# Splitting the layer-0 gate matmul output across two PSUM banks by stationary row tile, with the matching Vector engine read

A Trainium2 kernel in raw Bass, reviewed for correctness before it was run.

## The reference

~~~python
import numpy as np
import jax
import jax.numpy as jnp
def _softmax(x, axis=-1):
    return jax.nn.softmax(x, axis=axis)
def _gelu(x):
    return jax.nn.gelu(x, approximate=True)
def _silu(x):
    return jax.nn.silu(x)
def _sigmoid(x):
    return jax.nn.sigmoid(x)
def _layernorm(x, axis=-1, eps=1e-05):
    m = jnp.mean(x, axis=axis, keepdims=True)
    v = jnp.var(x, axis=axis, keepdims=True)
    return (x - m) / jnp.sqrt(v + eps)
def _scatter_add(tgt, idx, src, axis=0):
    return tgt.at[idx].add(src)
def _segment_sum(src, seg, n):
    return jax.ops.segment_sum(src, seg, n)
kernel_name = 'mk_gnn_preln_d2_gnn_r64_6a6c5a'
def setup_inputs(seed: int=0):
    np.random.seed(seed)
    _w = jnp.asarray
    def _rec_inputs():
        import jax
        import jax.numpy as jnp
        _gk = jax.random.key(seed)
        x = -0.0007083 + 1.001 * jax.random.normal(jax.random.fold_in(_gk, 1), (100000, 48), jnp.float32)
        src = jax.random.randint(jax.random.fold_in(_gk, 2), (25000,), 0, 100000, jnp.int32)
        dst = jnp.minimum((100000 * jax.random.uniform(jax.random.fold_in(_gk, 3), (25000,)) ** 2.0).astype(jnp.int32), 99999)
        _o = jnp.argsort(dst, stable=True)
        src = src[_o]
        dst = dst[_o]
        edge_attr_40 = jax.random.uniform(jax.random.fold_in(_gk, 13), (25000, 40), jnp.float32, 0.0, 1)
        edge_type_8 = jax.random.randint(jax.random.fold_in(_gk, 15), (25000,), 0, 8, jnp.int32)
        edge_weight = jax.random.uniform(jax.random.fold_in(_gk, 16), (25000,), jnp.float32, 0.0, 6.99999)
        edge_weight1 = jax.random.uniform(jax.random.fold_in(_gk, 17), (25000, 1), jnp.float32, 0.0, 1)
        node_type_119 = jax.random.randint(jax.random.fold_in(_gk, 18), (100000,), 0, 119, jnp.int32)
        node_vec = jax.random.uniform(jax.random.fold_in(_gk, 19), (100000,), jnp.float32, 0.0, 1.49999)
        return (x, src, dst, edge_attr_40, edge_type_8, edge_weight, edge_weight1, node_type_119, node_vec)
    x, src, dst, edge_attr_40, edge_type_8, edge_weight, edge_weight1, node_type_119, node_vec = _rec_inputs()
    def _L0_gnn_setup():
        import jax, jax.numpy as jnp
        import numpy as np
        CUTOFF = 6.0
        LN_EPS = 1e-05
        key = jax.random.key(seed)
        ks = jax.random.split(key, 16)
        N, E, H, R, NEL, G = (50000, 12500, 48, 40, 119, 32)
        inp = {'h': jax.random.normal(ks[0], (N, H), jnp.float32), 'edge_index': jax.random.randint(ks[1], (2, E), 0, N, jnp.int64), 'edge_attr': jax.random.uniform(ks[2], (E, R), jnp.float32), 'distances': jax.random.uniform(ks[3], (E,), jnp.float32) * 7.0, 'atom_z': jax.random.randint(ks[4], (N,), 0, NEL, jnp.int64), 'node_mult': jax.random.uniform(ks[5], (N,), jnp.float32) + 0.5, 'batch': jnp.zeros((N,), jnp.int64), 'W1': jax.random.normal(ks[6], (H, R), jnp.float32) / np.sqrt(R), 'b1': jax.random.normal(ks[7], (H,), jnp.float32) * 0.01, 'W2': jax.random.normal(ks[8], (H, H), jnp.float32) / np.sqrt(H), 'b2': jax.random.normal(ks[9], (H,), jnp.float32) * 0.01, 'emb': jax.random.normal(ks[10], (NEL, G), jnp.float32) * 0.01, 'adaptW': jax.random.normal(ks[11], (G, G), jnp.float32) * 0.01, 'gamma': jnp.ones((H,), jnp.float32), 'beta': jnp.zeros((H,), jnp.float32)}
        return inp
    _L0_gnn_all = _L0_gnn_setup()
    _L0_gnn_in = {k: v for k, v in _L0_gnn_all.items() if k in ('W1', 'b1', 'W2', 'b2', 'emb', 'adaptW', 'gamma', 'beta')}
    del _L0_gnn_all
    def _L1_gnn_setup():
        import jax, jax.numpy as jnp
        import numpy as np
        N_NODES = 50000
        N_EDGES = 25000
        IN_FEAT = 48
        OUT_FEAT = 48
        NUM_RELS = 8
        key = jax.random.key(seed)
        ks = jax.random.split(key, 9)
        s1 = float(np.sqrt(2.0) * np.sqrt(6.0 / (IN_FEAT + IN_FEAT)))
        s2 = float(np.sqrt(2.0) * np.sqrt(6.0 / (IN_FEAT + OUT_FEAT)))
        return {'inputs': jax.random.normal(ks[0], (N_NODES, IN_FEAT), dtype=jnp.float32), 'norm': jax.random.uniform(ks[1], (N_EDGES, 1), dtype=jnp.float32), 'weight1': jax.random.uniform(ks[2], (NUM_RELS, IN_FEAT, IN_FEAT), jnp.float32, -s1, s1), 'weight2': jax.random.uniform(ks[3], (NUM_RELS, IN_FEAT, OUT_FEAT), jnp.float32, -s2, s2), 'bias1': jax.random.normal(ks[4], (IN_FEAT,), dtype=jnp.float32) * 0.1, 'bias2': jax.random.normal(ks[5], (OUT_FEAT,), dtype=jnp.float32) * 0.1, 'src': jax.random.randint(ks[6], (N_EDGES,), 0, N_NODES, dtype=jnp.int64) if jax.config.jax_enable_x64 else jax.random.randint(ks[6], (N_EDGES,), 0, N_NODES).astype(jnp.int32), 'dst': jax.random.randint(ks[7], (N_EDGES,), 0, N_NODES).astype(jnp.int32), 'rel_type': jax.random.randint(ks[8], (N_EDGES,), 0, NUM_RELS).astype(jnp.int32)}
    _L1_gnn_all = _L1_gnn_setup()
    _L1_gnn_in = {k: v for k, v in _L1_gnn_all.items() if k in ('weight1', 'weight2', 'bias1', 'bias2')}
    del _L1_gnn_all
    return {'x': x, 'src': src, 'dst': dst, 'edge_attr_40': edge_attr_40, 'edge_type_8': edge_type_8, 'edge_weight': edge_weight, 'edge_weight1': edge_weight1, 'node_type_119': node_type_119, 'node_vec': node_vec, 'L0_gnn_W1': _L0_gnn_in['W1'], 'L0_gnn_b1': _L0_gnn_in['b1'], 'L0_gnn_W2': _L0_gnn_in['W2'], 'L0_gnn_b2': _L0_gnn_in['b2'], 'L0_gnn_emb': _L0_gnn_in['emb'], 'L0_gnn_adaptW': _L0_gnn_in['adaptW'], 'L0_gnn_gamma': _L0_gnn_in['gamma'], 'L0_gnn_beta': _L0_gnn_in['beta'], 'L1_gnn_weight1': _L1_gnn_in['weight1'], 'L1_gnn_weight2': _L1_gnn_in['weight2'], 'L1_gnn_bias1': _L1_gnn_in['bias1'], 'L1_gnn_bias2': _L1_gnn_in['bias2']}
def reference(x, src, dst, edge_attr_40, edge_type_8, edge_weight, edge_weight1, node_type_119, node_vec, L0_gnn_W1, L0_gnn_b1, L0_gnn_W2, L0_gnn_b2, L0_gnn_emb, L0_gnn_adaptW, L0_gnn_gamma, L0_gnn_beta, L1_gnn_weight1, L1_gnn_weight2, L1_gnn_bias1, L1_gnn_bias2):
    import jax
    import jax.numpy as jnp
    def _L0_gnn_ref(h, edge_index, edge_attr, distances, atom_z, node_mult, batch, W1, b1, W2, b2, emb, adaptW, gamma, beta):
        import jax, jax.numpy as jnp
        import numpy as np
        CUTOFF = 6.0
        LN_EPS = 1e-05
        src, dst = (edge_index[0], edge_index[1])
        N = h.shape[0]
        gate = jax.nn.silu(edge_attr @ W1.T + b1) @ W2.T + b2
        ei = emb[atom_z[src]]
        ej = emb[atom_z[dst]]
        adapt_logit = jnp.sum(ei * (ej @ adaptW.T), axis=-1, keepdims=True)
        gate = gate + adapt_logit
        cw = jnp.where(distances < CUTOFF, 0.5 * (jnp.cos(jnp.pi * distances / CUTOFF) + 1.0), 0.0)
        mj = node_mult[dst]
        msg = gate * h[dst] * (cw * mj)[:, None]
        agg = jax.ops.segment_sum(msg, src, num_segments=N)
        tot = jax.ops.segment_sum(mj, src, num_segments=N)
        agg = agg / jnp.clip(tot, 1e-08, None)[:, None]
        x = h + agg
        mu = jnp.mean(x, axis=-1, keepdims=True)
        var = jnp.mean(jnp.square(x - mu), axis=-1, keepdims=True)
        return (x - mu) / jnp.sqrt(var + LN_EPS) * gamma + beta
    def _L1_gnn_ref(inputs, norm, weight1, weight2, bias1, bias2, src, dst, rel_type):
        import jax, jax.numpy as jnp
        import numpy as np
        N_NODES = 50000
        N_EDGES = 25000
        IN_FEAT = 48
        OUT_FEAT = 48
        NUM_RELS = 8
        h1 = jax.nn.relu(jnp.einsum('ni,rij->nrj', inputs, weight1) + bias1)
        h2 = jnp.einsum('nrj,rjo->nro', h1, weight2)
        msg = h2[src, rel_type] * norm
        agg = jax.ops.segment_sum(msg, dst, num_segments=inputs.shape[0])
        return jax.nn.relu(agg + bias2)
    edge_index = jnp.stack([src, dst])
    batch0 = jnp.zeros((100000,), jnp.int32)
    h = jnp.maximum(_layernorm(x, axis=-1), 0.0)
    x = x + _L0_gnn_ref(h, edge_index, edge_attr_40, edge_weight, node_type_119, node_vec, batch0, L0_gnn_W1, L0_gnn_b1, L0_gnn_W2, L0_gnn_b2, L0_gnn_emb, L0_gnn_adaptW, L0_gnn_gamma, L0_gnn_beta)
    h = jnp.maximum(_layernorm(x, axis=-1), 0.0)
    x = x + _L1_gnn_ref(h, edge_weight1, L1_gnn_weight1, L1_gnn_weight2, L1_gnn_bias1, L1_gnn_bias2, src, dst, edge_type_8)
    return x
_drawn_inputs = setup_inputs
def setup_inputs(seed=0):
    import zlib
    import numpy as np
    out = dict(_drawn_inputs(seed))
    spreads = {'L0_gnn_gamma': (1.0, 0.2), 'L0_gnn_beta': (0.0, 0.1)}
    factors = {'node_vec': 64.0,
     'L0_gnn_b1': 56.771,
     'L0_gnn_b2': 38.141,
     'L0_gnn_emb': 64.0,
     'L0_gnn_adaptW': 64.0,
     'L1_gnn_bias1': 5.931}
    for name, (base, spread) in spreads.items():
        noise = np.random.default_rng([zlib.crc32(name.encode()), seed]).standard_normal(out[name].shape)
        drawn = base * np.exp(spread * noise) if base else spread * noise
        out[name] = jnp.asarray(drawn.astype(out[name].dtype))
    for name, factor in factors.items():
        out[name] = (out[name] * factor).astype(out[name].dtype)
    return out
~~~

## The kernel before

This version failed with a data race:

~~~text
PsumBankConflict: PSUM bank conflict (core 0): PE WRITE(ps_m) and the earlier PE WRITE(ps_m) both use PSUM bank 2, partitions 0-31, and nothing orders them: the earlier instruction is PE instruction #42 and engine PE is only synchronized with PE instructions through #24. PSUM collision: two Tensor Engine matmuls from different row tiles (stationary operands at SBUF partitions 0 and 64, tiling mode 64x128) write the same PSUM bank quadrant (partitions 0-127 and 0-127) without ordering. The PE array runs different row tiles of one tiling mode concurrently; on trn2 this is NRT error 1004 (PSUM_COLLISION) at 4 or more fp32 columns per matmul and silently wrong sums at 1-2 columns. Order the two with a semaphore wait, or put them on different banks. (neuron-cc's scheduler fences such pairs, in a pass concourse does not run; Tile serializes the accesses to each PSUM bank.)
Prior Instruction I-4154 :  PE Matmult out=[dt.float32@ps_m_set+304:[[512, 128], [1, 48]]] in=[dt.float32@w2b_sb_set:[[48, 49], [1, 48]], dt.float32@gate_in_0_set+128:[[256, 49], [1, 128]]] start_tensor_calc=True stop_tensor_calc=True tile_size=(64, 128) tile_position=(0, 0) 
Current Instruction I-4155 :  PE Matmult out=[dt.float32@ps_m_set+352:[[512, 128], [1, 48]]] in=[dt.float32@w2b_sb_set+3072:[[48, 49], [1, 48]], dt.float32@gate_in_0_set+16384:[[256, 49], [1, 128]]] start_tensor_calc=True stop_tensor_calc=True tile_size=(64, 128) tile_position=(64, 0) 
~~~

Parts that the change does not touch are left out, as marked.

~~~python
from contextlib import ExitStack
import concourse.bass as bass
from concourse import mybir
import numpy as np
F32 = mybir.dt.float32
I32 = mybir.dt.int32
BF16 = mybir.dt.bfloat16
ALU = mybir.AluOpType
ACT = mybir.ActivationFunctionType
AX_X = mybir.AxisListType.X
P = 128
N = 100000
E = 25000
H = 48
RAD = 40
NREL = 8
NTYPE = 119
GEMB = 32
CUTOFF = 6.0
EPS = 1e-5
TILES = 4
BE = TILES * P
NBLOCK = -(-E // BE)
COLS = NBLOCK * TILES
NR = 16
NP = NBLOCK * P * NR
NT = NP + TILES * P
NULL = N
assert NULL < NP
TW = H + 2
AW = H + 1
XW = 2 * AW
G = TILES + NR
LO = 2 * P
NHI = NP // LO
assert NHI * LO == NP
CW1 = NREL * H
KC = CW1 // P
OFF = -1.0e30
HALF = 64
PC = NR * H
KEPT = PC + 2 * G
AHEAD = 24
ARRIVE = 8
LAG = 12
T2S = 3
FILLS = 14
FILLN = NT * XW // FILLS
assert FILLN * FILLS == NT * XW and FILLN % P == 0
SLOTS = 4
POOL_SET = 14
CONSTS = 13
# ... lines 53 to 58 left out
WIN = max(place(TILES, 2), place(TILES, TILES))
def build(nc, table, both, xt_in_dram, types, edge_src, edge_dst, src_rows, dst_rows, edge_feat, dist, norm, rel,
          w1t, b1, w2b, embt, adaptt, gamma, beta, rw1, rb1, rw2, rb2, out):
    agg0 = nc.dram_tensor("agg0", [2 * NT, AW], F32).ap()
    agg1 = nc.dram_tensor("agg1", [NT, H], F32).ap()
    kept = nc.dram_tensor("kept", [NBLOCK, P, KEPT], F32).ap()
    x_mid = nc.dram_tensor("x_mid", [NBLOCK, P, PC], F32).ap()
    low = nc.dram_tensor("low", [NBLOCK, BE], BF16).ap()
# ... lines 67 to 72 left out
    with ExitStack() as ctx:
        def sb(name, shape, dt=F32):
            return ctx.enter_context(nc.sbuf_tensor(name, shape, dt))
        def sem(name):
            return ctx.enter_context(nc.semaphore(name))
# ... lines 78 to 139 left out
        ec = sb("ec", [P, TILES, H])
        ecsq = sb("ecsq", [P, TILES, H])
        rstd = sb("rstd", [P, TILES])
        coef = sb("coef", [P, TILES])
        coef_r = sb("coef_r", [P, TILES])
        hdst = sb("hdst", [P, TILES, H])
        onehot = sb("onehot", [P, TILES, NTYPE])
        onehot_t = sb("onehot_t", [NTYPE, BE])
        logit = sb("logit", [P, TILES])
        ahead = sb("ahead", [P, TILES])
        turned = sb("turned", [P, TILES])
        gate_in = pair_of(sb, "gate_in", [P, BE // 2])
        glog = sb("glog", [P, TILES, H])
        raw = sb("raw", [P, TILES, H])
        msum = sb("msum", [P, TILES])
        mmean = sb("mmean", [P, TILES])
        msg = pair_of(sb, "msg", [P, TILES, AW])
        t2 = ring_of(sb, T2S, "t2", [P, G, XW])
        kept_in = ring_of(sb, T2S, "kept_in", [P, TILES * H + KEPT])
        junk_l = t2[0][:, :, :].rearrange("p r w -> p (r w)")
        junk_q = t2[1][:, :, :].rearrange("p r w -> p (r w)")
        asum = sb("asum", [P, TILES])
        amean = sb("amean", [P, TILES])
        ac = sb("ac", [P, TILES, H])
        asq = sb("asq", [P, TILES, H])
        arl = sb("arl", [P, TILES, H])
        avar = sb("avar", [P, TILES])
        arsum = sb("arsum", [P, TILES])
        armean = sb("armean", [P, TILES])
        tot = sb("tot", [P, G])
        rtot = sb("rtot", [P, G])
        ktot = sb("ktot", [P, G])
        u = sb("u", [P, G, H])
        y = sb("y", [P, G, H])
        ysq = sb("ysq", [P, G, H])
        yssq = sb("yssq", [P, G])
        yvar = sb("yvar", [P, G])
        ystd = sb("ystd", [P, G])
        yrstd = sb("yrstd", [P, G])
        ynrm = sb("ynrm", [P, G, H])
        ygam = sb("ygam", [P, G, H])
        x2 = pair_of(sb, "x2", [P, G, H])
        x2b = sb("x2b", [P, TILES, H])
        stat = sb("stat", [P, TILES])
        nmean = sb("nmean", [P, TILES])
        cen = sb("cen", [P, TILES, H])
        sq = sb("sq", [P, TILES, H])
        evar = sb("evar", [P, TILES])
        estd = sb("estd", [P, TILES])
        erstd = sb("erstd", [P, TILES])
        h2 = sb("h2", [P, TILES, HALF])
        h2_t = sb("h2_t", [P, BE // 2])
        hid1 = sb("hid1", [P, KC, 2, BE // 2])
        msg1_t = sb("msg1_t", [P, BE // 2])
        msg1 = sb("msg1", [P, TILES, H])
        ahead1 = sb("ahead1", [P, TILES])
        turned1 = sb("turned1", [P, TILES])
        once1 = pair_of(sb, "once1", [P, TILES], I32)
        sums1 = pair_of(sb, "sums1", [P, TILES, H])
        agg_last = [v[:, 0:NR, :].rearrange("p r h -> p (r h)") for v in (u, y, ysq, ynrm)]
        x_last = [v[:, 0:PC] for v in (kept_out[0], kept_out[1], xt[0], xt[1])]
        x_beta = [v[:, 0:NR, :] for v in x2]
        out_sb = [v[:, :, :].rearrange("p r h -> p (r h)") for v in (rl[0], rl[1], sqd[0], sqd[1])]
        def psum(name, shape):
            return ctx.enter_context(nc.psum_tensor(name, shape, F32))
        ps_t = psum("ps_t", [P, 512])
        ps_q = psum("ps_q", [P, 512])
        ps_m = psum("ps_m", [P, 512])
        ps_s = psum("ps_s", [P, 512])
        ps_k = pair_of(psum, "ps_k", [P, 2, 512])
        ps_c = ps_k[0]
        ps_l = [ps_k[1][:, a, 0:NHI] for a in range(2)]
        ps_h1 = ps_m[:, 0:BE // 2]
        ps_gate = ps_m[:, BE // 2:BE // 2 + TILES * H]
        nodes_in = ring_of(sem, ARRIVE, "nodes_in")
        rows_in = pair_of(sem, "rows_in")
        feat_in = pair_of(sem, "feat_in")
        lows_in = pair_of(sem, "lows_in")
        xt_in = pair_of(sem, "xt_in")
        kept_stored = pair_of(sem, "kept_stored")
        chunk_in = ring_of(sem, T2S, "chunk_in")
        ends_in = ring_of(sem, T2S, "ends_in")
        kept_got = ring_of(sem, T2S, "kept_got")
        x_stored = pair_of(sem, "x_stored")
        last_in = ring_of(sem, SLOTS, "last_in")
        out_stored = ring_of(sem, SLOTS, "out_stored")
        names = ("idx_in consts_in types_in_done src_in_done rw1_in rb1_in wide_set agg1_set low_stored added0 added1 "
                 "pool_set vec_set act_set pe_set keys_set low_set "
                 "low_hot_done low_done zsel_done onehot_done turned_t_done onehot_t_done q_done logit_done "
                 "xsum_done xmean_done ec_done ecsq_done var_e_done var_d_done std_done es_done c_done rl_done sqd_done "
                 "rsum_done rmean_done pc_done same_done turned_done once_done coef_done rstd_done coef_r_done hdst_done "
                 "h1_done gate_in_done gate_done glog_done raw_done msum_done mmean_done msg_done weight_done sums_done "
                 "sums_copied "
                 "asum_done amean_done ac_done asq_done arl_done avar_done arsum_done armean_done astd_done aes_done apc_done "
                 "tot_done rtot_done ktot_done u_done y_done ysq_done yssq_done yvar_done ystd_done yrstd_done ynrm_done "
                 "ygam_done x2_done x2b_done stat_done nmean_done cen_done sq_done evar_done estd_done erstd_done rel_done "
                 "h2_done h2t_done h2t_copied k0_done k1_done k2_done relu0_done relu1_done relu2_done m1_done m1_copied "
                 "m1t_done msg1_done same1_done turned1_done once1_done sums1_done sums1_copied "
                 "x_beta_done out_done").split()
        S = {n: sem(n) for n in names}
        def need(eng, semaphore, value):
            if value > 0:
                eng.wait_ge(semaphore, value)
        def uses(b, slots):
            return b // slots + 1
        blk = ctx.enter_context(nc.Block())
        @blk.sync
        def _(sp):
            def bc(a, n):
                return a.rearrange("(o n) -> o n", o=1).to_broadcast([P, n])
            def load_feat(b):
                need(sp, S["h1_done"], b - 1)
                sp.dma_start(feat[b % 2][:, :], edge_feat[b]).then_inc(feat_in[b % 2], 16)
            def load_rows(b):
                need(sp, S["same_done"], b - 1)
                sp.dma_start(rows[b % 2][:, :], src_rows[b:b + 1, :].to_broadcast([P, BE])).then_inc(rows_in[b % 2], 16)
            def load_lows(b):
                need(sp, S["low_hot_done"], b - 1)
                sp.dma_start(lows[b % 2][:, :], low[b:b + 1, :].to_broadcast([P, BE])).then_inc(lows_in[b % 2], 16)
            def load_xt(c):
                need(sp, S["c_done"], c - 1)
                sp.dma_start(xt[c % 2][0:2 * H, :], xt_in_dram[c]).then_inc(xt_in[c % 2], 16)
            sp.dma_start(dst_all[:, :], edge_dst).then_inc(S["idx_in"], 16)
            sp.dma_start(src_in[:, :], src_rows).then_inc(S["src_in_done"], 16)
            sp.dma_start(src_all[:, :], edge_src).then_inc(S["idx_in"], 16)
            sp.dma_start(types_in[:, :], types).then_inc(S["types_in_done"], 16)
            load_xt(0)
            load_rows(0)
            load_feat(0)
            sp.dma_start(adaptt_sb[:, :], adaptt).then_inc(S["consts_in"], 16)
            sp.dma_start(embt_sb[:, :], embt).then_inc(S["consts_in"], 16)
            sp.dma_start(dist_sb[:, :], dist).then_inc(S["consts_in"], 16)
            sp.dma_start(w1t_sb[:, :], w1t).then_inc(S["consts_in"], 16)
            for h in (0, HALF):
                sp.dma_start(b1_sb[h:h + H, :], b1.rearrange("(n o) -> n o", o=1)).then_inc(S["consts_in"], 16)
                sp.dma_start(w2b_sb[h:h + H + 1, :], w2b).then_inc(S["consts_in"], 16)
            sp.dma_start(gamma_b[:, :], bc(gamma, H)).then_inc(S["consts_in"], 16)
            sp.dma_start(beta_b[:, :], bc(beta, H)).then_inc(S["consts_in"], 16)
            sp.dma_start(rb2_b[:, :], bc(rb2, H)).then_inc(S["consts_in"], 16)
            sp.dma_start(norm_all[:, :], norm).then_inc(S["consts_in"], 16)
            sp.dma_start(rel_all[:, :], rel).then_inc(S["consts_in"], 16)
# ... lines 281 to 318 left out
            def load_rows1(b):
                need(sp, S["same1_done"], b - 1)
                sp.dma_start(rows[b % 2][:, :], dst_rows[b:b + 1, :].to_broadcast([P, BE])).then_inc(rows_in[b % 2], 16)
            for b in range(T2S):
                load_chunk(b)
# ... lines 324 to 343 left out
        def _(pool):
# ... lines 345 to 371 left out
            nc.gpsimd.iota(turn1_all[:, :], pattern=[[0, NBLOCK], [P, TILES]], base=NP, channel_multiplier=1,
                           allow_small_or_imprecise_dtypes=True).then_inc(S["pool_set"], 1)
            nc.gpsimd.memset(gate_in[0][:, :], 1.0).then_inc(S["pool_set"], 1)
            nc.gpsimd.memset(gate_in[1][:, :], 1.0).then_inc(S["pool_set"], 1)
            nc.gpsimd.memset(half_pi[:, :], float(np.pi / 2)).then_inc(S["pool_set"], 1)
            nc.gpsimd.memset(eps[:, :], EPS).then_inc(S["pool_set"], 1)
# ... lines 378 to 447 left out
        def _(pe):
            mm = nc.tensor.matmul
            pe.wait_ge(S["consts_in"], 16 * CONSTS)
            mm(ps_t[0:GEMB, 0:NTYPE], adaptt_sb[:, :], embt_sb[:, :], start=True, stop=True).then_inc(S["pe_set"], 1)
            pe.wait_ge(S["vec_set"], 1)
            mm(ps_q[0:NTYPE, 0:NTYPE], embt_sb[:, :], ada[:, :], start=True, stop=True).then_inc(S["pe_set"], 1)
            pe.wait_ge(S["pool_set"], POOL_SET + 6)
            pe.wait_ge(S["vec_set"], 4)
            def centred(c):
                need(pe, xt_in[c % 2], 16 * uses(c, 2))
                need(pe, S["rl_done"], c)
                need(pe, S["sqd_done"], c)
                for q in range(NR // 2):
                    last = mm(ps_c[:, q // 4, q % 4 * 2 * H:(q % 4 + 1) * 2 * H], xt[c % 2][0:2 * H, q * P:(q + 1) * P], centre[:, :],
                              start=True, stop=True)
                last.then_inc(S["c_done"], 1)
            def lookup(b, t):
                if t == 0:
                    pe.wait_ge(S["low_hot_done"], b + 1)
                need(pe, S["zsel_done"], b * TILES + t - 1)
                mm(ps_l[t % 2], low_hot[:, 0, t * P:(t + 1) * P], types_lo[:, 0, :], start=True, stop=False)
                mm(ps_l[t % 2], low_hot[:, 1, t * P:(t + 1) * P], types_lo[:, 1, :], start=False,
                   stop=True).then_inc(S["low_done"], 1)
            def h1(b):
                pe.wait_ge(feat_in[b % 2], 16 * uses(b, 2))
                need(pe, S["gate_in_done"], b)
                for h in range(2):
                    last = mm(ps_h1[HALF * h:HALF * h + H, :], w1t_sb[:, :], feat[b % 2][:, h * (BE // 2):(h + 1) * (BE // 2)],
                              start=True, stop=True)
                last.then_inc(S["h1_done"], 1)
            def sums_within(w, width, kept_same, m):
                for t in range(TILES):
                    a = t - t % w
                    for v in range(t, a + w):
                        at = place(v, w) + (t - a) * P
                        last = mm(ps_s[:, t * width:(t + 1) * width], kept_same[:, at:at + P], m[:, v, :],
                                  start=(v == t), stop=(v == a + w - 1))
                return last
            def sums0(b):
                pe.wait_ge(S["msg_done"], b + 1)
                pe.wait_ge(S["weight_done"], b + 1)
                pe.wait_ge(S["same_done"], b + 1)
                need(pe, S["sums_copied"], b)
                sums_within(window0(b), AW, same[b % 2], msg[b % 2]).then_inc(S["sums_done"], 1)
            h1(0)
            for t in range(TILES):
                lookup(0, t)
            centred(0)
            for b in range(NBLOCK):
                pe.wait_ge(S["onehot_done"], b + 1)
                need(pe, S["onehot_t_done"], b)
                for t in range(TILES):
                    last = nc.tensor.transpose(ps_t[0:NTYPE, t * P:(t + 1) * P], onehot[:, t, :], ident[:, :])
                last.then_inc(S["turned_t_done"], 1)
                if b > 0:
                    sums0(b - 1)
                if b + 1 < NBLOCK:
                    lookup(b + 1, 0)
                    lookup(b + 1, 1)
                pe.wait_ge(S["onehot_t_done"], b + 1)
                need(pe, S["logit_done"], b)
                for t in range(TILES):
                    last = mm(ps_q[:, t * NTYPE:(t + 1) * NTYPE], onehot_t[:, t * P:(t + 1) * P], q_sb[:, :], start=True, stop=True)
                last.then_inc(S["q_done"], 1)
                if b + 1 < NBLOCK:
                    centred(b + 1)
                pe.wait_ge(S["gate_in_done"], b + 1)
                need(pe, S["glog_done"], b)
                for t in range(TILES):
                    h = HALF * (t // 2)
                    last = mm(ps_gate[:, t * H:(t + 1) * H], gate_in[b % 2][h:h + H + 1, t % 2 * P:(t % 2 + 1) * P],
                              w2b_sb[h:h + H + 1, :], start=True, stop=True)
                last.then_inc(S["gate_done"], 1)
                if b + 1 < NBLOCK:
                    h1(b + 1)
                    lookup(b + 1, 2)
                    lookup(b + 1, 3)
            sums0(NBLOCK - 1)
            pe.wait_ge(S["rw1_in"], 3 * 16)
            pe.wait_ge(S["rb1_in"], 2 * 16 * NREL)
            for b in range(2, NBLOCK + 3):
                e, f = b - 2, b - 3
                if e < NBLOCK:
                    pe.wait_ge(S["rel_done"], e + 1)
                    pe.wait_ge(S["h2_done"], e + 1)
                    need(pe, S["h2t_copied"], e)
                    for q in range(TILES // 2):
                        last = nc.tensor.transpose(ps_t[:, q * P:(q + 1) * P],
                                                   h2[:, 2 * q:2 * q + 2, :].rearrange("p t w -> p (t w)"), ident[:, :])
                    last.then_inc(S["h2t_done"], 1)
                if f >= 0:
                    pe.wait_ge(S["m1_copied"], f + 1)
                    need(pe, S["msg1_done"], f)
                    for t in range(TILES // 2):
                        last = nc.tensor.transpose(ps_q[:, t * P:(t + 1) * P], msg1_t[:, t * P:(t + 1) * P], ident[:, :])
                    last.then_inc(S["m1t_done"], 1)
                if e < NBLOCK:
                    pe.wait_ge(S["h2t_copied"], e + 1)
                    for k in range(KC):
                        if k == 0:
                            need(pe, S["relu2_done"], e)
                        if k == 1:
                            need(pe, S["relu1_done"], e)
                        if k == 2:
                            pe.wait_ge(S["relu0_done"], e + 1)
                        for h in range(2):
                            last = mm(ps_k[k % 2][:, h, 0:BE // 2], rw1_sb[HALF * h:HALF * h + H + NREL, k * P:(k + 1) * P],
                                      h2_t[HALF * h:HALF * h + H + NREL, :], start=True, stop=True)
                        last.then_inc(S[f"k{k}_done"], 1)
                if f >= 0:
                    pe.wait_ge(S["same1_done"], f + 1)
                    pe.wait_ge(S["msg1_done"], f + 1)
                    need(pe, S["sums1_copied"], f)
                    sums_within(window1(f), H, same[f % 2], msg1).then_inc(S["sums1_done"], 1)
                if e < NBLOCK:
                    need(pe, S["m1_copied"], e)
                    for k in range(KC):
                        pe.wait_ge(S[f"relu{k}_done"], e + 1)
                        for h in range(2):
                            last = mm(ps_m[HALF * h:HALF * (h + 1), 0:BE // 2], rw2_sb[:, k, :], hid1[:, k, h, :],
                                      start=(k == 0), stop=(k == KC - 1))
                    last.then_inc(S["m1_done"], 1)
        @blk.scalar
        def _(act):
            A = nc.scalar.activation
            for f in range(FILLS):
                act.dma_start(fill_to[f], fill_from[f]).then_inc(S["wide_set"], 16)
            act.wait_ge(S["pool_set"], POOL_SET)
            act.wait_ge(S["vec_set"], 5)
            A(cw_b[:, :], cw_a[:, :], ACT.Sin, bias=half_pi[:, :], scale=-float(np.pi) / CUTOFF).then_inc(S["act_set"], 1)
            act.wait_ge(S["consts_in"], 16 * CONSTS)
            def hidden(c):
                s = c % 2
                act.wait_ge(S["c_done"], c + 1)
                need(act, S["pc_done"], c - 1)
                need(act, S["var_d_done"], c - 1)
                A(sqd[s][:, :, :].rearrange("p (h r) f -> p h (r f)", h=2), ps_c[:, :, 0:NR // 2 * H], ACT.Square).then_inc(S["sqd_done"], 1)
                A(rl[s][:, :, :].rearrange("p (h r) f -> p h (r f)", h=2), ps_c[:, :, 0:NR // 2 * H], ACT.Relu).then_inc(S["rl_done"], 1)
            def gate_hidden(b):
                act.wait_ge(S["h1_done"], b + 1)
                need(act, S["gate_done"], b - 1)
                for h in (0, HALF):
                    last = A(gate_in[b % 2][h:h + H, :], ps_h1[h:h + H, :], ACT.Silu, bias=b1_sb[h:h + H, :], scale=1.0)
                last.then_inc(S["gate_in_done"], 1)
            def sums0_copy(b):
                act.wait_ge(S["sums_done"], b + 1)
                need(act, S["added0"], 16 * TILES * (b - LAG + 1))
                nc.scalar.copy(sums[b % LAG][:, :, :].rearrange("p t w -> p (t w)"), ps_s[:, 0:TILES * AW]).then_inc(S["sums_copied"], 1)
            gate_hidden(0)
            hidden(0)
# ... lines 598 to 618 left out
            for b in range(-1, NBLOCK + 3):
# ... lines 620 to 625 left out
                if 0 <= g:
                    act.wait_ge(S["m1t_done"], g + 1)
                    need(act, S["sums1_done"], g)
                    for t in range(TILES):
                        c = g * TILES + t
                        last = A(msg1[:, t, :], ps_q[:, t * HALF:t * HALF + H], ACT.Copy, scale=norm_all[:, c:c + 1])
                    last.then_inc(S["msg1_done"], 1)
                if a < NBLOCK:
                    act.wait_ge(S["ac_done"], a + 1)
# ... lines 635 to 655 left out
                if 0 <= g:
                    act.wait_ge(S["sums1_done"], g + 1)
                    need(act, S["added1"], 16 * TILES * (g - 1))
                    nc.scalar.copy(sums1[g % 2][:, :, :].rearrange("p t w -> p (t w)"), ps_s[:, 0:TILES * H]).then_inc(S["sums1_copied"], 1)
                if a < NBLOCK:
                    act.wait_ge(S["avar_done"], a + 1)
# ... lines 662 to 672 left out
                if 0 <= f < NBLOCK:
                    act.wait_ge(S["m1_done"], f + 1)
                    need(act, S["m1t_done"], f)
                    nc.scalar.copy(msg1_t[:, :], ps_m[:, 0:BE // 2]).then_inc(S["m1_copied"], 1)
            for b in range(NBLOCK):
                s = b % SLOTS
# ... lines 679 to 681 left out
        def _(dve):
            V = nc.vector
            def cols(a, n):
                return a.unsqueeze(2).to_broadcast([P, a.shape[1], n])
            def each(a, n):
                return a.unsqueeze(1).to_broadcast([P, n, a.shape[1]])
            dve.wait_ge(S["src_in_done"], 16)
            V.tensor_scalar(low_int[:, :], src_in[:, :], LO - 1, None, ALU.bitwise_and).then_inc(S["low_set"], 1)
# ... lines 690 to 713 left out
            def low_masks(b):
                dve.wait_ge(lows_in[b % 2], 16 * uses(b, 2))
                need(dve, S["low_done"], b * TILES)
                for k in range(2):
                    last = V.tensor_scalar(low_hot[:, k, :], lows[b % 2][:, :], iota_lo[:, k:k + 1], None, ALU.is_equal)
                last.then_inc(S["low_hot_done"], 1)
            def type_of(b, t):
                c = b * TILES + t
# ... lines 722 to 735 left out
            def same_up_to(b, w, keys, counts):
                for t in range(TILES):
                    n = P * (t % w + 1)
                    at = place(t, w)
                    first = (t - t % w) * P
                    last = V.scalar_tensor_tensor(out=same[b % 2][:, at:at + n], in0=rows[b % 2][:, first:first + n],
                                                  scalar=keys[:, b * TILES + t:b * TILES + t + 1], in1=upto[:, BE - n:BE],
                                                  op0=ALU.is_equal, op1=ALU.mult, accum_out=counts[:, t:t + 1])
                return last
            for b in range(NBLOCK):
                s = b % 2
                at = b * TILES
                node = nodes[b % AHEAD]
                if b + 1 < NBLOCK:
                    low_masks(b + 1)
                dve.wait_ge(nodes_in[b % ARRIVE], 16 * TILES * uses(b, ARRIVE))
                need(dve, S["turned_t_done"], b)
                V.tensor_tensor(onehot[:, :, :], each(iota_type[:, :], TILES),
                                node[:, :, H + 1:H + 2].bitcast(I32).to_broadcast([P, TILES, NTYPE]),
                                ALU.is_equal).then_inc(S["onehot_done"], 1)
                V.tensor_reduce(xsum[:, :], node[:, :, 0:H], AX_X, ALU.add).then_inc(S["xsum_done"], 1)
                dve.wait_ge(S["sqd_done"], b + 1)
                need(dve, S["std_done"], b)
                V.tensor_reduce(var[:, TILES:G], sqd[s][:, :, :], AX_X, ALU.add).then_inc(S["var_d_done"], 1)
                dve.wait_ge(S["xsum_done"], b + 1)
                V.tensor_scalar(xmean[:, :], xsum[:, :], -1.0 / H, None, ALU.mult).then_inc(S["xmean_done"], 1)
                dve.wait_ge(rows_in[s], 16 * uses(b, 2))
                need(dve, S["sums_done"], b - 1)
                same_up_to(b, window0(b), src_all, ahead).then_inc(S["same_done"], 1)
                dve.wait_ge(S["xmean_done"], b + 1)
                need(dve, S["ecsq_done"], b)
                V.tensor_tensor(ec[:, :, :], node[:, :, 0:H], cols(xmean[:, :], H), ALU.add).then_inc(S["ec_done"], 1)
                if b + 1 < NBLOCK:
                    type_of(b + 1, 0)
                    type_of(b + 1, 1)
                dve.wait_ge(S["rl_done"], b + 1)
                V.tensor_reduce(rsum[:, :], rl[s][:, :, :], AX_X, ALU.add).then_inc(S["rsum_done"], 1)
                dve.wait_ge(S["ecsq_done"], b + 1)
                V.tensor_reduce(var[:, 0:TILES], ecsq[:, :, :], AX_X, ALU.add).then_inc(S["var_e_done"], 1)
                dve.wait_ge(S["rsum_done"], b + 1)
                V.tensor_scalar(rmean[:, :], rsum[:, :], -1.0 / H, None, ALU.mult).then_inc(S["rmean_done"], 1)
                dve.wait_ge(S["same_done"], b + 1)
                V.scalar_tensor_tensor(out=turned[:, :], in0=ahead[:, :], scalar=1.0, in1=turn0_all[:, at:at + TILES], op0=ALU.is_gt,
                                       op1=ALU.mult).then_inc(S["turned_done"], 1)
                V.tensor_tensor(coef[:, :], node[:, :, H:H + 1].rearrange("p t o -> p (t o)"), cw_all[:, at:at + TILES],
                                ALU.mult).then_inc(S["coef_done"], 1)
                dve.wait_ge(S["rmean_done"], b + 1)
                need(dve, kept_stored[s], 16 * (b // 2))
                V.tensor_tensor(kept_out[s][:, 0:PC].rearrange("p (r f) -> p r f", r=NR), rl[s][:, :, :], cols(rmean[:, :], H),
                                ALU.add).then_inc(S["pc_done"], 1)
                dve.wait_ge(S["turned_done"], b + 1)
                need(dve, S["added0"], 16 * TILES * (b - LAG + 1))
                V.tensor_tensor(once[b % LAG][:, :], key_all[:, at:at + TILES], turned[:, :], ALU.add).then_inc(S["once_done"], 1)
                dve.wait_ge(S["var_d_done"], b + 1)
                dve.wait_ge(S["var_e_done"], b + 1)
                V.tensor_scalar(kept_out[s][:, PC + G:KEPT], var[:, :], EPS / H, EPS * EPS, ALU.mult, ALU.add).then_inc(S["es_done"], 1)
                if b + 1 < NBLOCK:
                    type_of(b + 1, 2)
                    type_of(b + 1, 3)
                dve.wait_ge(S["std_done"], b + 1)
                V.reciprocal(rstd[:, :], kept_out[s][:, PC:PC + TILES]).then_inc(S["rstd_done"], 1)
                dve.wait_ge(S["q_done"], b + 1)
                dve.wait_ge(S["zsel_done"], (b + 1) * TILES)
                for t in range(TILES):
                    last = V.scalar_tensor_tensor(out=junk_q[:, t * NTYPE:(t + 1) * NTYPE], in0=iota_type[:, :], scalar=zs_all[:, at + t:at + t + 1],
                                                  in1=ps_q[:, t * NTYPE:(t + 1) * NTYPE], op0=ALU.is_equal, op1=ALU.mult,
                                                  accum_out=logit[:, t:t + 1])
                last.then_inc(S["logit_done"], 1)
                dve.wait_ge(S["rstd_done"], b + 1)
                dve.wait_ge(S["coef_done"], b + 1)
                V.tensor_tensor(coef_r[:, :], coef[:, :], rstd[:, :], ALU.mult).then_inc(S["coef_r_done"], 1)
                dve.wait_ge(S["logit_done"], b + 1)
                dve.wait_ge(S["gate_done"], b + 1)
                V.tensor_tensor(glog[:, :, :], ps_gate.rearrange("p (t h) -> p t h", t=TILES), cols(logit[:, :], H),
                                ALU.add).then_inc(S["glog_done"], 1)
                dve.wait_ge(S["coef_r_done"], b + 1)
                V.scalar_tensor_tensor(out=hdst[:, :, :], in0=ec[:, :, :], scalar=0.0, in1=cols(coef_r[:, :], H), op0=ALU.max,
                                       op1=ALU.mult).then_inc(S["hdst_done"], 1)
                dve.wait_ge(S["hdst_done"], b + 1)
                dve.wait_ge(S["glog_done"], b + 1)
                V.tensor_tensor(raw[:, :, :], glog[:, :, :], hdst[:, :, :], ALU.mult).then_inc(S["raw_done"], 1)
                dve.wait_ge(S["raw_done"], b + 1)
                V.tensor_reduce(msum[:, :], raw[:, :, :], AX_X, ALU.add).then_inc(S["msum_done"], 1)
                dve.wait_ge(S["msum_done"], b + 1)
                V.tensor_scalar(mmean[:, :], msum[:, :], -1.0 / H, None, ALU.mult).then_inc(S["mmean_done"], 1)
                dve.wait_ge(S["mmean_done"], b + 1)
                need(dve, S["sums_done"], b - 1)
                V.tensor_tensor(msg[s][:, :, 0:H], raw[:, :, :], cols(mmean[:, :], H), ALU.add).then_inc(S["msg_done"], 1)
            S2 = TILES * H
            ST, ES = S2 + PC, S2 + PC + G
            for b in range(-1, NBLOCK + 2):
                a, e, d = b + 1, b - 1, b - 2
                yes = 0 <= b < NBLOCK
                on = t2[b % T2S]
                on_a = t2[a % T2S]
                kin = kept_in[b % T2S]
                kin_a = kept_in[a % T2S]
                if yes:
                    dve.wait_ge(chunk_in[b % T2S], 16 * uses(b, T2S))
                    V.tensor_scalar(tot[:, :], on[:, :, XW - 1:XW].rearrange("p r o -> p (r o)"), 1e-8, None, ALU.max).then_inc(S["tot_done"], 1)
                if a < NBLOCK:
                    dve.wait_ge(ends_in[a % T2S], 16 * TILES * uses(a, T2S))
                    V.tensor_reduce(asum[:, :], on_a[:, 0:TILES, 0:H], AX_X, ALU.add).then_inc(S["asum_done"], 1)
                if yes:
                    dve.wait_ge(S["tot_done"], b + 1)
                    V.reciprocal(rtot[:, :], tot[:, :]).then_inc(S["rtot_done"], 1)
                if 0 <= e < NBLOCK:
                    dve.wait_ge(S["x2b_done"], e + 1)
                    V.tensor_reduce(stat[:, :], x2b[:, :, :], AX_X, ALU.add).then_inc(S["stat_done"], 1)
                if a < NBLOCK:
                    dve.wait_ge(S["asum_done"], a + 1)
                    V.tensor_scalar(amean[:, :], asum[:, :], -1.0 / H, None, ALU.mult).then_inc(S["amean_done"], 1)
                if yes:
                    dve.wait_ge(S["rtot_done"], b + 1)
                    dve.wait_ge(kept_got[b % T2S], 16 * uses(b, T2S))
                    dve.wait_ge(S["astd_done"], b + 1)
                    V.tensor_tensor(ktot[:, :], rtot[:, :], kin[:, ST:ST + G], ALU.mult).then_inc(S["ktot_done"], 1)
                if 0 <= e < NBLOCK:
                    dve.wait_ge(S["stat_done"], e + 1)
                    V.tensor_scalar(nmean[:, :], stat[:, :], -1.0 / H, None, ALU.mult).then_inc(S["nmean_done"], 1)
                if a < NBLOCK:
                    dve.wait_ge(S["amean_done"], a + 1)
                    need(dve, S["arl_done"], a)
                    V.tensor_tensor(ac[:, :, :], on_a[:, 0:TILES, 0:H], cols(amean[:, :], H), ALU.add).then_inc(S["ac_done"], 1)
                if yes:
                    dve.wait_ge(S["ktot_done"], b + 1)
                    V.tensor_tensor(u[:, :, :], on[:, :, AW:AW + H], cols(ktot[:, :], H), ALU.mult).then_inc(S["u_done"], 1)
                if 0 <= e < NBLOCK:
                    dve.wait_ge(S["nmean_done"], e + 1)
                    V.tensor_tensor(cen[:, :, :], x2b[:, :, :], cols(nmean[:, :], H), ALU.add).then_inc(S["cen_done"], 1)
                    need(dve, S["h2t_done"], e)
                    V.tensor_tensor(h2[:, :, H:H + NREL], each(iota_rel[:, :], TILES),
                                    rel_all[:, e * TILES:(e + 1) * TILES].unsqueeze(2).to_broadcast([P, TILES, NREL]),
                                    ALU.is_equal).then_inc(S["rel_done"], 1)
                if yes:
                    dve.wait_ge(S["u_done"], b + 1)
                    dve.wait_ge(S["apc_done"], b + 1)
                    need(dve, S["ysq_done"], b)
                    V.tensor_tensor(y[:, :, :], u[:, :, :], kin[:, 0:S2 + PC].rearrange("p (r f) -> p r f", f=H), ALU.add).then_inc(S["y_done"], 1)
                if 0 <= d:
                    dve.wait_ge(rows_in[d % 2], 16 * (uses(NBLOCK - 1 - d % 2, 2) + uses(d, 2)))
# ... lines 877 to 907 left out
                if a < NBLOCK:
                    dve.wait_ge(S["armean_done"], a + 1)
                    V.tensor_tensor(kin_a[:, 0:S2].rearrange("p (t f) -> p t f", f=H), arl[:, :, :], cols(armean[:, :], H),
                                    ALU.add).then_inc(S["apc_done"], 1)
                if 0 <= e < NBLOCK:
# ... lines 913 to 918 left out
                if 0 <= e < NBLOCK:
                    dve.wait_ge(S["erstd_done"], e + 1)
                    V.scalar_tensor_tensor(out=h2[:, :, 0:H], in0=cen[:, :, :], scalar=0.0, in1=cols(erstd[:, :], H), op0=ALU.max,
                                           op1=ALU.mult).then_inc(S["h2_done"], 1)
                if yes:
                    dve.wait_ge(S["ystd_done"], b + 1)
                    V.reciprocal(yrstd[:, :], ystd[:, :]).then_inc(S["yrstd_done"], 1)
                    dve.wait_ge(S["yrstd_done"], b + 1)
                    V.tensor_tensor(ynrm[:, :, :], y[:, :, :], cols(yrstd[:, :], H), ALU.mult).then_inc(S["ynrm_done"], 1)
                    dve.wait_ge(S["ynrm_done"], b + 1)
                    V.tensor_tensor(ygam[:, :, :], ynrm[:, :, :], each(gamma_b[:, :], G), ALU.mult).then_inc(S["ygam_done"], 1)
# ... lines 930 to 944 left out
def kernel(**inputs):
# ... lines 946 to 995 left out
    for name, v in arrays.items():
        v = np.ascontiguousarray(v)
        given[f"in_{name}"] = v
        aps.append(nc.dram_tensor(f"in_{name}", v.shape, mybir.dt.from_np(v.dtype), kind="ExternalInput").ap())
    out = nc.dram_tensor("out_0", (NP, H), F32, kind="ExternalOutput").ap()
# ... lines 1001 to 1004 left out
~~~

## The change

The four gate matmuls of a block use stationary operands at partitions 0 and 64, so they run on two row tiles, and those two tiles must not write the same PSUM bank without ordering. The two single-bank tensors `ps_m` and `ps_s` become one two-bank tensor `ps_ms`, and `ps_gate` becomes a view over columns 256-351 of both banks. Tiles 0-1 go to the first bank and tiles 2-3 to the second, with no extra PSUM used. The Vector add that forms `glog` reads both banks through a four-dimensional view.

~~~diff
--- before.py
+++ after.py
@@ -203,15 +203,16 @@
         def psum(name, shape):
             return ctx.enter_context(nc.psum_tensor(name, shape, F32))
         ps_t = psum("ps_t", [P, 512])
         ps_q = psum("ps_q", [P, 512])
-        ps_m = psum("ps_m", [P, 512])
-        ps_s = psum("ps_s", [P, 512])
+        ps_ms = psum("ps_ms", [P, 2, 512])
+        ps_m = ps_ms[:, 0, :]
+        ps_s = ps_ms[:, 1, :]
         ps_k = pair_of(psum, "ps_k", [P, 2, 512])
         ps_c = ps_k[0]
         ps_l = [ps_k[1][:, a, 0:NHI] for a in range(2)]
         ps_h1 = ps_m[:, 0:BE // 2]
-        ps_gate = ps_m[:, BE // 2:BE // 2 + TILES * H]
+        ps_gate = ps_ms[:, :, BE // 2:BE // 2 + 2 * H]
         nodes_in = ring_of(sem, ARRIVE, "nodes_in")
         rows_in = pair_of(sem, "rows_in")
         feat_in = pair_of(sem, "feat_in")
         lows_in = pair_of(sem, "lows_in")
@@ -514,9 +515,9 @@
                 pe.wait_ge(S["gate_in_done"], b + 1)
                 need(pe, S["glog_done"], b)
                 for t in range(TILES):
                     h = HALF * (t // 2)
-                    last = mm(ps_gate[:, t * H:(t + 1) * H], gate_in[b % 2][h:h + H + 1, t % 2 * P:(t % 2 + 1) * P],
+                    last = mm(ps_gate[:, t // 2, t % 2 * H:(t % 2 + 1) * H], gate_in[b % 2][h:h + H + 1, t % 2 * P:(t % 2 + 1) * P],
                               w2b_sb[h:h + H + 1, :], start=True, stop=True)
                 last.then_inc(S["gate_done"], 1)
                 if b + 1 < NBLOCK:
                     h1(b + 1)
@@ -805,9 +806,10 @@
                 dve.wait_ge(S["coef_done"], b + 1)
                 V.tensor_tensor(coef_r[:, :], coef[:, :], rstd[:, :], ALU.mult).then_inc(S["coef_r_done"], 1)
                 dve.wait_ge(S["logit_done"], b + 1)
                 dve.wait_ge(S["gate_done"], b + 1)
-                V.tensor_tensor(glog[:, :, :], ps_gate.rearrange("p (t h) -> p t h", t=TILES), cols(logit[:, :], H),
+                V.tensor_tensor(glog[:, :, :].rearrange("p (g t) h -> p g t h", g=2), ps_gate.rearrange("p g (t h) -> p g t h", h=H),
+                                logit[:, :].rearrange("p (g t) -> p g t", g=2).unsqueeze(3).to_broadcast([P, 2, 2, H]),
                                 ALU.add).then_inc(S["glog_done"], 1)
                 dve.wait_ge(S["coef_r_done"], b + 1)
                 V.scalar_tensor_tensor(out=hdst[:, :, :], in0=ec[:, :, :], scalar=0.0, in1=cols(coef_r[:, :], H), op0=ALU.max,
                                        op1=ALU.mult).then_inc(S["hdst_done"], 1)
~~~

## The check

The check is the build for the chip, then a run in the instruction-level simulator with its race detector on. The run must end, and the outputs must be finite and agree with the reference within bounds. The ways it can end:

A. it passes
B. a data race: two accesses to the same memory (SBUF, PSUM or DRAM) that nothing orders, a PSUM bank conflict among them
C. a semaphore race: a wait that different increments can meet, or an increment or clear that is not ordered with a wait and can change what the wait sees
D. deadlock or hang: instructions wait on each other for ever, whether the build finds the cycle, the simulator stops, or the run times out
E. NaN or inf turns up in an output or on the way
F. wrong values: finite, but they differ from the reference by more than the check allows
G. a read of memory that was never written or still holds another tile's data, or an access out of bounds
H. the build refuses the kernel: no space, an operand or instruction that the hardware rules do not allow, or a check of the builder such as low-precision accumulation
I. the chip stops the program with an error

## The review, before the run

**The reported fault.** Row tile 0 (t = 0, 1) now writes bank 2 (`ps_ms[:, 0]`) and row tile 64 (t = 2, 3) writes bank 3 (`ps_ms[:, 1]`). The reported pair t=1/t=2 is on different banks, so that collision is gone. The other 64-row pair, the phase-2 `ps_k[k % 2][:, h, ...]` matmuls, already separates h by bank.

**Bank 2: h1 against glog (least trust).** `ps_h1` is columns 0-255 of bank 2 and half of `ps_gate` is columns 256-351 of the same bank.
- After gate(b), PE goes straight to `h1(b + 1)`. Its waits are `feat_in` and `need(pe, S["gate_in_done"], b)`, which here means `gate_in_done >= b+1`.
- Gate(b) already waited for that same value, so it says nothing about `glog`. The `feat_in` load is a prefetch whose shown wait is only an older `h1_done`.
- On the Vector side, `glog` waits for `logit_done` and `gate_done >= b+1`, neither of which covers h1(b+1).
- PE's only wait on `glog_done` is `need(pe, S["glog_done"], b)` before the gate matmuls, and it guards block b-1.

With b = 0, PE writes h1(1) to partitions 0-47 and 64-111 of bank 2 while DVE reads partitions 0-127 of bank 2 for glog(0). All four quadrants are shared and nothing orders the two.

The columns are disjoint, but the Trainium skill's PSUM page says that two engines on one bank and quadrant collide even at disjoint columns. The earlier tool message also named bank and partitions for disjoint columns (304 and 352). This pair existed before the change, but the old run stopped at gate(0), ahead of h1(1), so it was never tested. ACT's `gate_hidden(b+1)` read of bank 2 has the same gap against glog(b).

**Bank 3: new sharing.** `ps_s` holds sums in columns 0-195, and the gate uses columns 256-351, so no bytes overlap.
- sums0(b) waits for `msg_done >= b+1`, which follows glog(b): safe.
- Gate(b) against ACT's `sums0_copy(b-1)` is doubtful. Gate(b) has no wait on `sums_copied >= b`; that wait comes only in the next `sums0`.
- `gate_in_done >= b+1` helps only if ACT runs the copy before `gate_hidden(b)`. gate_hidden(0) runs before the loop, and sums0(b-1) is issued one PE trip after h1(b), so the reverse order is likely. The ACT loop is not shown. This would first arise at b = 1.

**Checked and found safe.**
- Accumulation bits: `start=True` in the gate clears bits over bank 3, but every sums group in `sums_within` is closed by then in PE program order. Data are not cleared.
- PSUM space: 1 + 1 + 2 + 4 = 8 banks, as before.
- Indexing: `ps_gate[:, t // 2, t % 2 * H:...]` gives [128, 48] within one bank.
- The Vector add: tile index is 2g+t in `glog`, `ps_gate` and `logit` alike, so the values match the old flat layout. Each operand has three free dimensions (2, 2, 48), within the 3-D patterns of a tensor_tensor, and only one input is in PSUM.
- A read over two banks in one instruction already occurs for `ps_c`.
- `ps_m` and `ps_s` are now access patterns rather than handles; every visible use only slices them.
- Phase 2: `ps_m` is guarded by `m1_copied` and `ps_s` by `sums1_copied`, unchanged.
- Semaphores: no increment or wait changed, so there is no new deadlock or count mismatch.
- Uninitialised reads: every `ps_gate` column is written before `gate_done`, and the ones row of `gate_in` is memset.
- Numerics: same operands, dtype and order of sums.

**What would fix it.** h1(b+1) needs a wait for `glog_done >= b+1`, or its own bank. Gate(b) needs `sums_copied >= b`.

Chances: A 9%, B 85%, C 1%, D 1%, E 0.5%, F 1%, G 0.5%, H 2%, I 0%.
Forecast: B.

## The result

The version failed with a data race.

~~~text
PsumBankConflict: PSUM bank conflict (core 0): DVE READ(ps_ms) and the earlier Activation READ(ps_ms) both use PSUM bank 2, partitions 0-31, and nothing orders them: the earlier instruction is Activation instruction #26 and engine DVE is only synchronized with Activation instructions through #25. Two engines may not access one 2048-byte PSUM bank within the same 32-partition quadrant at the same time, reads included and whether or not their bytes overlap (here partitions 0-47 on Activation and 0-127 on DVE): the bank is one single-ported RAM per partition and the hardware does not arbitrate. On trn2 the NEFF runs to completion and NRT reports TRAINIUM_NC_ERROR_TYPE_PSUM_COLLISION (NRT_EXEC_COMPLETED_WITH_ERR, code 1004), a colliding read can return corrupted data and a colliding Activation or DVE write is mostly dropped; measured for every pairing of a PE write, an Activation read or write and a DVE read or write in one block, clean across quadrants and across banks. Order the two with a semaphore wait, or put them on different banks. (neuron-cc's scheduler fences such pairs, in a pass concourse does not run; Tile serializes the accesses to each PSUM bank.)
Prior Instruction I-8853 : ACT Activation wait:S[h1_done]>=2 out=[dt.float32@gate_in_1_set:[[256, 48], [1, 256]]] in=[dt.float32@ps_ms_set:[[1024, 48], [1, 256]], dt.float32@b1_sb_set:[[1, 48], [1, 1]], 1, 0] func=ActivationFunctionType.Silu 
Current Instruction I-12280 : DVE TensorTensor wait:S[gate_done]>=1 out=[dt.float32@glog_set:[[192, 128], [1, 192]]] in=[dt.float32@ps_ms_set+256:[[1024, 128], [512, 2], [1, 96]], dt.float32@logit_set:[[4, 128], [1, 4], [0, 48]]] op=AluOpType.add  update:S[glog_done]++1
~~~

## The repair

A later version passed the same check. Against the failing version:

~~~diff
--- before.py
+++ after.py
@@ -198,26 +198,25 @@
         sums1 = pair_of(sb, "sums1", [P, TILES, H])
         agg_last = [v[:, 0:NR, :].rearrange("p r h -> p (r h)") for v in (u, y, ysq, ynrm)]
         x_last = [v[:, 0:PC] for v in (kept_out[0], kept_out[1], xt[0], xt[1])]
         x_beta = [v[:, 0:NR, :] for v in x2]
         out_sb = [v[:, :, :].rearrange("p r h -> p (r h)") for v in (rl[0], rl[1], sqd[0], sqd[1])]
         def psum(name, shape):
             return ctx.enter_context(nc.psum_tensor(name, shape, F32))
         ps_t = psum("ps_t", [P, 512])
         ps_q = psum("ps_q", [P, 512])
-        ps_ms = psum("ps_ms", [P, 2, 512])
-        ps_m = ps_ms[:, 0, :]
-        ps_s = ps_ms[:, 1, :]
+        ps_m = psum("ps_m", [P, 512])
+        ps_s = psum("ps_s", [P, 512])
         ps_k = pair_of(psum, "ps_k", [P, 2, 512])
         ps_c = ps_k[0]
         ps_l = [ps_k[1][:, a, 0:NHI] for a in range(2)]
         ps_h1 = ps_m[:, 0:BE // 2]
-        ps_gate = ps_ms[:, :, BE // 2:BE // 2 + 2 * H]
+        ps_gate = ps_k[1][:, :, NHI:NHI + 2 * H]
         nodes_in = ring_of(sem, ARRIVE, "nodes_in")
         rows_in = pair_of(sem, "rows_in")
         feat_in = pair_of(sem, "feat_in")
         lows_in = pair_of(sem, "lows_in")
         xt_in = pair_of(sem, "xt_in")
         kept_stored = pair_of(sem, "kept_stored")
         chunk_in = ring_of(sem, T2S, "chunk_in")
         ends_in = ring_of(sem, T2S, "ends_in")
         kept_got = ring_of(sem, T2S, "kept_got")
@@ -445,33 +444,34 @@
                     gather_wide(b + lead, 2)
                     gather_wide(b + lead, 3)
             pool.wait_ge(S["added1"], 16 * COLS)
         @blk.tensor
         def _(pe):
             mm = nc.tensor.matmul
             pe.wait_ge(S["consts_in"], 16 * CONSTS)
             mm(ps_t[0:GEMB, 0:NTYPE], adaptt_sb[:, :], embt_sb[:, :], start=True, stop=True).then_inc(S["pe_set"], 1)
             pe.wait_ge(S["vec_set"], 1)
-            mm(ps_q[0:NTYPE, 0:NTYPE], embt_sb[:, :], ada[:, :], start=True, stop=True).then_inc(S["pe_set"], 1)
+            mm(ps_q[0:NTYPE, 0:NTYPE], ada[:, :], embt_sb[:, :], start=True, stop=True).then_inc(S["pe_set"], 1)
             pe.wait_ge(S["pool_set"], POOL_SET + 6)
             pe.wait_ge(S["vec_set"], 4)
             def centred(c):
                 need(pe, xt_in[c % 2], 16 * uses(c, 2))
                 need(pe, S["rl_done"], c)
                 need(pe, S["sqd_done"], c)
                 for q in range(NR // 2):
                     last = mm(ps_c[:, q // 4, q % 4 * 2 * H:(q % 4 + 1) * 2 * H], xt[c % 2][0:2 * H, q * P:(q + 1) * P], centre[:, :],
                               start=True, stop=True)
                 last.then_inc(S["c_done"], 1)
             def lookup(b, t):
                 if t == 0:
                     pe.wait_ge(S["low_hot_done"], b + 1)
                 need(pe, S["zsel_done"], b * TILES + t - 1)
+                need(pe, S["glog_done"], b - 1)
                 mm(ps_l[t % 2], low_hot[:, 0, t * P:(t + 1) * P], types_lo[:, 0, :], start=True, stop=False)
                 mm(ps_l[t % 2], low_hot[:, 1, t * P:(t + 1) * P], types_lo[:, 1, :], start=False,
                    stop=True).then_inc(S["low_done"], 1)
             def h1(b):
                 pe.wait_ge(feat_in[b % 2], 16 * uses(b, 2))
                 need(pe, S["gate_in_done"], b)
                 for h in range(2):
                     last = mm(ps_h1[HALF * h:HALF * h + H, :], w1t_sb[:, :], feat[b % 2][:, h * (BE // 2):(h + 1) * (BE // 2)],
                               start=True, stop=True)
@@ -506,29 +506,29 @@
                     lookup(b + 1, 0)
                     lookup(b + 1, 1)
                 pe.wait_ge(S["onehot_t_done"], b + 1)
                 need(pe, S["logit_done"], b)
                 for t in range(TILES):
                     last = mm(ps_q[:, t * NTYPE:(t + 1) * NTYPE], onehot_t[:, t * P:(t + 1) * P], q_sb[:, :], start=True, stop=True)
                 last.then_inc(S["q_done"], 1)
                 if b + 1 < NBLOCK:
                     centred(b + 1)
+                if b + 1 < NBLOCK:
+                    lookup(b + 1, 2)
+                    lookup(b + 1, 3)
+                    h1(b + 1)
                 pe.wait_ge(S["gate_in_done"], b + 1)
-                need(pe, S["glog_done"], b)
+                pe.wait_ge(S["zsel_done"], TILES * min(b + 2, NBLOCK))
                 for t in range(TILES):
                     h = HALF * (t // 2)
                     last = mm(ps_gate[:, t // 2, t % 2 * H:(t % 2 + 1) * H], gate_in[b % 2][h:h + H + 1, t % 2 * P:(t % 2 + 1) * P],
                               w2b_sb[h:h + H + 1, :], start=True, stop=True)
                 last.then_inc(S["gate_done"], 1)
-                if b + 1 < NBLOCK:
-                    h1(b + 1)
-                    lookup(b + 1, 2)
-                    lookup(b + 1, 3)
             sums0(NBLOCK - 1)
             pe.wait_ge(S["rw1_in"], 3 * 16)
             pe.wait_ge(S["rb1_in"], 2 * 16 * NREL)
             for b in range(2, NBLOCK + 3):
                 e, f = b - 2, b - 3
                 if e < NBLOCK:
                     pe.wait_ge(S["rel_done"], e + 1)
                     pe.wait_ge(S["h2_done"], e + 1)
                     need(pe, S["h2t_copied"], e)
~~~

## Which parts matter

Each of these was run through the same check:

- the repair without its part at lines 207 to 209 (from `ps_ms = psum("ps_ms", [P, 2, 512])`) of the failing version: passed the check
- the repair without its part at lines 469 to 469 (from `mm(ps_l[t % 2], low_hot[:, 0, t * P:(t + 1) * P], types_lo[:, 0, :], s`) of the failing version: passed the check
- only the part of the repair at lines 214 to 214 (from `ps_gate = ps_ms[:, :, BE // 2:BE // 2 + 2 * H]`) of the failing version: failed with a data race ("PsumBankConflict: PSUM bank conflict (core 0): PE WRITE(ps_k_1) and the earlier DVE READ(ps_k_1) both use PSUM bank 6, partitions 0-31, and nothing orders them: the earlier instruction is DVE instruction #35 and engine PE is only synchronized with DVE instructions through #26. Two engines may not access one 2048-byte PSUM bank within the same 32-partition quadrant at the same time, reads included and whether or not their bytes overlap (here partitions 0-127 on DVE and 0-127 on PE): the bank is one single-ported RAM per partition and the hardware does not")
- only the part of the repair at lines 515 to 516 (from `pe.wait_ge(S["gate_in_done"], b + 1)`) of the failing version: failed with a data race ("PsumBankConflict: PSUM bank conflict (core 0): PE WRITE(ps_ms) and the earlier Activation READ(ps_ms) both use PSUM bank 2, partitions 0-31, and nothing orders them: the earlier instruction is Activation instruction #26 and engine PE is only synchronized with Activation instructions through #22. Two engines may not access one 2048-byte PSUM bank within the same 32-partition quadrant at the same time, reads included and whether or not their bytes overlap (here partitions 0-47 on Activation and 0-127 on PE): the bank is one single-ported RAM per partition ")
- only the part of the repair at lines 522 to 525 (from `if b + 1 < NBLOCK:`) of the failing version: deadlocked ("DeadlockException: Deadlock detected! / simulate(): machine quiescent with 10 timeline(s) still parked — deadlock: /   core 0 I-11784: parked on SemWait { wait: SyncWait { sync_type: semaphore, id: 155, ant_name: Some("low_done"), wait_mode: sem_ge_imm, wait_value: Some(7), wait_reg: None }, receive_overhead_ns: 7 }")
- the repair without its part at lines 454 to 454 (from `mm(ps_q[0:NTYPE, 0:NTYPE], embt_sb[:, :], ada[:, :], start=True, stop=`) of the failing version: gave wrong values ("output 0 (100000, 48): relative error 2.602e-01 (under 2e-2 is asked for); farthest at (32888, 22): 7.1506028175354 for -7.9654765129089355")

## Why

**The fault.** The change moved half of `ps_gate` to bank 3 but left the other half beside `ps_h1` in bank 2: `ps_h1 = ps_m[:, 0:BE // 2]` and columns 256-351 of `ps_ms[:, 0]`. Two engines read that bank with nothing between them.

- The earlier instruction waits `S[h1_done]>=2` and writes `gate_in_1`. In `gate_hidden(b)` the wait is b + 1, so b = 1: ScalarE reads h1(1) on partitions 0-47.
- The later instruction waits `S[gate_done]>=1`, so it is glog(0): VectorE reads 128 partitions of banks 2 and 3.

After gate(0), PE issues `h1(1)`, then `lookup(1, 2)` and `lookup(1, 3)`. ScalarE may start `gate_hidden(1)` once `h1_done` is 2; its other wait, `need(act, S["gate_done"], b - 1)`, is zero here. glog(0) waits for `logit_done` and `gate_done`, and no visible wait makes VectorE follow `gate_hidden(1)`. The message agrees: DVE is synchronized with Activation through #25, and the read is #26.

The PE write of h1(1) is a different matter. VectorE runs `type_of(1, 2)` and `type_of(1, 3)` before glog(0). The deadlocked run shows a waiter on `low_done` 7, which is lookup(1,2) (four lookups of block 0, then the third of block 1). So h1(1) precedes glog(0), and of these two accesses the ScalarE read is the loose one. The body of `type_of` is left out, so this is inferred.

**The repair.** `ps_gate = ps_k[1][:, :, NHI:NHI + 2 * H]` leaves h1 and its ScalarE reader alone in bank 2 during layer 0. That is a true cure for the reported pair, but it puts the gate in the lookup banks 6 and 7. Alone it raced: a PE write against a VectorE read in bank 6. This fits gate(0) against the `type_of(1, 0)` read; the instructions are not printed.

The block at 515-516 handles that. The lookups of block b + 1 now come before gate(b), and `pe.wait_ge(S["zsel_done"], TILES * min(b + 2, NBLOCK))` holds gate(b) until their reads are over. The move is necessary: with lookups 2 and 3 still after the gate, that wait could not be met.

- Alone, this block puts h1(1) ahead of gate(0) in bank 2, and a 128-partition PE write races ScalarE #26.
- Removing the old calls at 522-525 belongs with it. Alone, that removal leaves lookup(1,2) unissued and deadlocks on `low_done` 7.

The three parts work together. No run drops just one of them.

**What has nothing to do with the race.**
- Lines 207-209, the return to separate `ps_m` and `ps_s`: the repair passes without them.
- The added `need(pe, S["glog_done"], b - 1)` in `lookup`: passes without it. `sums0(b - 2)` already waits for `msg_done`, which follows that glog. The same chain makes the removed `need(pe, S["glog_done"], b)` before the gate redundant.
- The swap at 454 cures a second, hidden fault. A matmul gives lhsT.T @ rhs, so the old order made q[i, j] = emb_i · (W emb_j), reading `adaptt` as the transpose of adaptW and `ada` as a copy of the first product (both are set in lines left out). Rows are picked by `onehot`, built from the `node` rows that also feed `hdst`; columns are picked by `zs_all`, the source type. The reference needs W applied to the destination embedding, so q was transposed. Without the swap the repair gives relative error 2.602e-01.

**Not settled.** Whether gate(b) in bank 3 also raced `sums0_copy(b - 1)`; the ScalarE loop is partly left out, and the repair removes the sharing. Whether moving `h1(b + 1)` ahead of the gate was needed is not run.

## On a chip

Yes, if the two reads overlap in time: the Trainium skill's PSUM page measured ScalarE-read against VectorE-read on one bank and quadrant raising `PSUM_COLLISION`, disjoint columns included, with colliding readers mostly getting wrong data. How often they would overlap in this kernel is not shown. The transposed q matrix would give wrong values on a chip as well, by the matmul definition and the run without that swap.

## The review in hindsight

The letter and the bank were right. The deciding step was to see that `ps_h1` and half of `ps_gate` still share bank 2 and that `glog_done` guards only block b-1. The reported pair itself appears as "ACT's `gate_hidden(b+1)` read of bank 2 has the same gap against glog(b)."

Three real flaws remain. The leading pair, PE h1(1) against glog(0), was called unordered: "nothing orders the two". On the Vector side, only the waits next to `glog` were weighed for this pair. VectorE calls `type_of(b + 1, 2)` and `type_of(b + 1, 3)` earlier in the trip, and PE issues their lookups after `h1(b + 1)`.

The same oversight spoils the first proposed fix, "h1(b+1) needs a wait for `glog_done >= b+1`". In PE order that wait would stand before lookup(b+1,2); in VectorE order, `type_of(b + 1, 2)` stands before glog(b). PE would wait for glog(b) and VectorE for the lookup: a deadlock by reading, not run. The alternative, "or its own bank", is nearer to what passed.

"Numerics: same operands, dtype and order of sums" compared the version with its predecessor, not with the reference. Writing out `mm(ps_q[0:NTYPE, 0:NTYPE], embt_sb[:, :], ada[:, :], ...)` as embt.T @ ada, then following `onehot` to the rows and `zs_all` to the columns, would have pointed to the transposed logit, given that `adaptt` is the transpose of adaptW and `ada` a copy of the first product, which the lines left out must confirm.

## What to carry to other kernels

When a change moves a matmul output to escape a PSUM conflict, list every engine that touches each bank, old and new, and find an ordering wait for each pair of engines that share a 32-partition quadrant of it, reads against reads included; disjoint columns do not help. Moving to a shared bank can need new waits, and those may need instructions reordered, or the wait can deadlock. Before calling a pair unordered or adding a wait, follow the waits of all earlier instructions on both engines. A kernel that stopped early has not had its values checked, so compare unchanged matmuls with the reference too.
